# A change to a kernel

A Trainium2 kernel in raw Bass. Each change is traced through the code before it is run; then its result is given, and at the end why.

## The inputs

From the reference program:

~~~python
kernel_name = 'mk_conv_attn_hybrid_d2_conv_nchw128_r2_a4537f'
~~~

The reference program's inputs, by name, type and shape:

~~~text
x: float32 [4, 64, 32, 32]
L0_conv_ln1_w: float32 [64]
L0_conv_ln1_b: float32 [64]
L0_conv_qkv_w: float32 [192, 64]
L0_conv_proj_w: float32 [64, 64]
L0_conv_proj_b: float32 [64]
L0_conv_ln2_w: float32 [64]
L0_conv_ln2_b: float32 [64]
L0_conv_fc1_w: float32 [128, 64]
L0_conv_fc1_b: float32 [128]
L0_conv_fc2_w: float32 [64, 128]
L0_conv_fc2_b: float32 [64]
L1_attn_Wq: float32 [512, 64]
L1_attn_Wk: float32 [512, 64]
L1_attn_Wv: float32 [512, 64]
L1_attn_Wu: float32 [64, 512]
L1_attn_bu: float32 [64]
L1_ffn_W: float32 [64, 64]
L1_ffn_V: float32 [64, 64]
L1_ffn_gamma: float32 [64]
L1_ffn_beta: float32 [64]
~~~

## The kernel

This version passes the check below. Parts that the changes do not touch are left out, as marked.

~~~python
from contextlib import ExitStack
import concourse.bass as bass
from concourse import mybir
F32 = mybir.dt.float32
BF16 = mybir.dt.bfloat16
I32 = mybir.dt.int32
ALU = mybir.AluOpType
ACT = mybir.ActivationFunctionType
AX_X = mybir.AxisListType.X
P = 128
B, C, N = 4, 64, 1024
HALF = N // 2
H0 = 4
HD = C // H0
# ... lines 15 to 24 stand in the diff
UNITS = KT * 2
H1 = 8
W = 32
# ... lines 28 to 31 left out
GK = W + TQ
# ... lines 33 to 44 left out
UPB = UPS // 2
RC = HALF // STAGES
GSEL = 2
UPG = GU // GSEL
UQ = NG * TQ
M1_ROWS = GSEL * PARTS * UPG
MASKED = -1e30
# ... lines 52 to 56 left out
FIRSTS = (6, 0, 0)
WARM = sum(L - first for first in FIRSTS[:-1])
ALL_PASSES = 2 * CH
# ... lines 60 to 68 stand in the diff
def project_stages(b):
    return [*layernorm_stages(b, 1), ("project", b), ("split", b), ("project_v", b)]
def max_stages(b, half, units, done=0):
# ... lines 72 to 77 left out
def merged(main, other, start=0):
    room = [ROOM.get(name, 1.0) for name, *_ in other]
    cost = [0.0 if i < start else COST.get(name, 1.0) for i, (name, *_) in enumerate(main)]
    out, done, total, through = [], 0, 0.0, 0.0
# ... lines 82 to 91 left out
UNIFY_CUT = 3
# ... lines 93 to 101 left out
def window_stages(b):
# ... lines 103 to 116 left out
    if len(unify) > 1:
        at = out.index(("blk_out", b, UNIFY_CUT)) + 1
# ... lines 119 to 125 left out
    for half in range(2):
# ... lines 127 to 170 left out
def build(nc, a, out):
    with ExitStack() as ctx:
        def sb(name, shape, dt=F32):
            return ctx.enter_context(nc.sbuf_tensor(name, shape, dt))
        def sem(name):
            return ctx.enter_context(nc.semaphore(name))
# ... lines 177 to 180 left out
        for which, cols in (("first", FIRST), ("rest", REST), ("early", EARLY)):
            at = 0
# ... lines 183 to 188 left out
        t["wfc1"] = t["wfc1"].rearrange("p (a m) -> p a m", a=2)
# ... lines 190 to 197 left out
        X = sb("X", [P, B, HALF])
        ln_d = sb("ln_d", [P, HALF])
        ln_q = sb("ln_q", [P, HALF])
# ... lines 201 to 210 stand in the diff
        QX = [x[0:KQ + PARTS, :, :, :] for x in QX_all]
        KX = [x[0:KQ + PARTS, :, :, :] for x in KX_all]
        VT = [sb(f"VT{i}", [P, KT, H0, HP]) for i in range(2)]
        part_max = sb("part_max", [P, ROWS, 2])
        neg_max = sb("neg_max", [P, PARTS, ROWS])
        mx_hi = sb("mx_hi", [PARTS * ROWS, P], BF16)
        mx_rest = sb("mx_rest", [PARTS * ROWS, P])
        mx_mid = sb("mx_mid", [PARTS * ROWS, P], BF16)
        mx_part = sb("mx_part", [PARTS * ROWS, P], BF16)
        rlog = sb("rlog", [P, 2, HALF])
        probs = sb("probs", [P, 2, H0, HALF])
# ... lines 222 to 225 left out
        x1 = sb("x1", [P, HALF])
        hid = o_norm
# ... lines 228 to 233 left out
        xh = sb("xh", [P, HALF])
# ... lines 235 to 241 left out
        sel = z[:, :, :, :].rearrange("p i h q -> p (i h q)").bitcast(BF16)[:, 0:2 * PARTS * TERMS * C]
        sel = sel.rearrange("p (q r t m) -> p q r t m", q=2, r=PARTS, t=TERMS)
# ... lines 244 to 246 left out
        m1_mid = sb("m1_mid", [PARTS * 2 * UPG, GSEL, P], BF16)
# ... lines 248 to 253 left out
        y0n, ydiff = (x[:, 0:B * CH].rearrange("p (b c) -> p b c", b=B) for x in (ln_q, ln_l))
# ... lines 255 to 257 left out
        res = probs[:, 1, :, :]
        T = ctx.enter_context(nc.psum_tensor("T", [P, 3, 512], F32))
        O = ctx.enter_context(nc.psum_tensor("O", [P, 512], F32))
# ... lines 261 to 268 stand in the diff
            xp_pad xbd_cast z_mm z_copied z_cast tok_mm tok_copied
            sel_zero sel_done lay_mm lay_in lay_in2
            sw_mm sw_max m1_rep m1_t m1_h m1_r m1_m m1_done
            s1_mm p1_exp den1_mm den1_log rden1_done pv1_mm y1_done fin_mm x3_even x3_done
            wx_mm wx_copied bn_part bn_own bn_mm bn_mean bn_shift bn_sq bn_var bn_log bn_rstd bn_a bn_b bn_done
            gram_mm gram_sum gram_share ydiff_m pre_mm y_done ends_mm y0_moved y0_done ydiff_a ydiff_b
            dmax_t flag_a flag_b xpre_mm xy_done xends_mm xy0_done res_done xres_done out_done""".split()
# ... lines 276 to 284 stand in the diff
            r0, r1 = unify_rounds(b, i) if which == 4 else (0, STAGES)
            return slice(r0 * RC, r1 * RC)
        def ln_in(b, which, i):
            return {1: X[:, b, :], 2: x1[:, :], 3: x2s[b % 2][:, :], 4: x3[:, b, :]}[which][:, ln_cols(b, which, i)]
        def apart(b, which=2):
            return b == B - 1 and which in (2, 3)
        def ln_bufs(b, which, i=0):
            return {n: x[:, ln_cols(b, which, i)] for n, x in (last_ln if apart(b, which) else own_ln).items()}
        def ln_bank(b, which, i, k):
# ... lines 294 to 300 stand in the diff
                bank = R[:, k, :]
            return bank[:, ln_cols(b, which, i)]
        def chunks(b, i):
            c = ln_cols(b, 4, i)
            return slice(c.start // L, c.stop // L)
# ... lines 306 to 319 stand in the diff
            return (R[:, half, :] if q else (R[:, 2, :], O[:, :])[half])
        def v_bank(b):
            return R[:, 2 if b < 2 else 0, :]
# ... lines 323 to 326 left out
        def ring_count(name, b, *rest):
            if name == "scores":
                return "exp_done", (b * UNITS + rest[0]) * H0 + rest[1] + 1
# ... lines 330 to 332 left out
        banks = [T[:, 0, :], T[:, 1, :], T[:, 2, :], R[:, 3, :], R[:, 0, :], R[:, 1, :], R[:, 2, :]]
# ... lines 334 to 371 left out
        def rnn_bank(step, i):
            bank = (T[:, 0, :], T[:, 1, :], T[:, 2, :], R[:, 3, :])[2 * i + step % 2]
            return bank[:, 0:COLS].rearrange("p (b c) -> p b c", b=BR)
        own_ln = {"ln_d": ln_d[:, :], "ln_q": ln_q[:, :], "ln_l": ln_l[:, :], "ln_r": ln_r[:, :]}
        def run(stages):
            for name, *args in timeline:
                if name in stages:
                    stages[name](*args)
        block = ctx.enter_context(nc.Block())
        @block.sync
        def _(sp):
            def load_x(b0, b1, signal):
                for half in range(2):
                    sp.dma_start(X[half_rows(half), b0:b1, :],
                                 a["x"][b0:b1, :, half * HALF:(half + 1) * HALF].rearrange("b c n -> c b n")).then_inc(g[signal], 16)
            load_x(0, 1, "x0_in")
            sp.dma_start(pack["first"][:], a["first"]).then_inc(g["first_in"], 16)
            sp.dma_start(pack["early"], a["early"]).then_inc(g["early_in"], 16)
            sp.dma_start(pack["rest"][:], a["rest"]).then_inc(g["rest_in"], 16)
            load_x(1, B, "x_in")
            def relayout(b):
                if b == 0:
# ... lines 394 to 413 stand in the diff
                    sp.dma_start(QX[b % 2][KQ + p:KQ + p + 1, half, :, :].rearrange("o h (t n) -> o (h t) n", n=P),
                                 mx_part[p * ROWS:(p + 1) * ROWS, :]).then_inc(g["shift_in"], 16)
            run({"split": relayout, "max_parts": shift_rows})
            def store():
                for half in range(2):
                    sp.dma_start(out[:, :, half * HALF:(half + 1) * HALF].rearrange("b c n -> c b n"),
                                 res[half_rows(half), :, :]).then_inc(g["out_done"], 16)
            sp.wait_ge(g["res_done"], 1)
            store()
            sp.wait_ge(g["out_done"], 32)
            sp.wait_ge(g["flag_b"], 1)
            moved = sp.value_load(flag[0:1, 0:1])
            with sp.If(moved):
                sp.wait_ge(g["xres_done"], 1)
                store()
                sp.wait_ge(g["out_done"], 64)
        @block.gpsimd
        def _(pool):
            nc.gpsimd.memset(eps[:], 1e-5).then_inc(g["pool_fills"], 1)
            nc.gpsimd.memset(sel, 0.0).then_inc(g["sel_zero"], 1)
# ... lines 434 to 436 left out
            for i in range(2):
                nc.gpsimd.memset(VT[i][:, :, :, HD:HD + 1], 1.0).then_inc(g["pool_fills"], 1)
# ... lines 439 to 441 left out
            for i in range(2):
                pool.wait_ge(g["pool_fills"], 6 + i)
                nc.gpsimd.memset(KX[i][KQ:KQ + PARTS, :, :, :], 1.0).then_inc(g["pool_fills"], 1)
        @block.tensor
        def _(pe):
            mm = nc.tensor.matmul
            def keep_clock(n, src=zeros16, bank=T[:, 2, :]):
                for _ in range(n):
                    mm(bank, src[:, 0:P], src[:, 0:512], start=True, stop=True)
            def ln_mean(b, which, i):
                if which == 1 and b >= 3:
                    pe.wait_ge(g["wx_copied"], b - 2)
                elif which == 1 and b:
                    pe.wait_ge(g["qk_rst"], 2 * b)
# ... lines 456 to 461 stand in the diff
                elif which == 2:
                    pe.wait_ge(g["x1_done"], b + 1)
                elif which == 3:
# ... lines 465 to 471 stand in the diff
                if b == B - 1 and which in (3, 4) and i + 1 == (unify_parts(b) if which == 4 else 1):
                    keep_clock(5, ones16)
                pe.wait_ge(g["ln_sq"], ln_no(b, which, i) + 1)
                mm(ln_bank(b, which, i, 1), t["mean_c"], ln_bufs(b, which, i)["ln_q"], start=True, stop=True).then_inc(g["ln_var"], 1)
# ... lines 476 to 484 stand in the diff
                elif b >= 2:
                    pe.wait_ge(g["qk_rst"], 2 * b + 1)
                for j in range(QT):
                    last = mm(v_bank(b)[:, j * P:(j + 1) * P], x_ln[:, j * P:(j + 1) * P], t["wv"], start=True, stop=True)
                last.then_inc(g["v_mm"], 1)
            def relay(b, h):
# ... lines 491 to 495 left out
                    if h == 1:
                        pe.wait_ge(g["lay_in2"], 1)
                for k in range(PARTS):
# ... lines 499 to 512 stand in the diff
            def max_piece(b, half, i):
                h, rest = divmod(i, QT * 2)
# ... lines 515 to 521 stand in the diff
                    pe.wait_ge(g["lay_in"], laid(h, 2))
                    if h == 0:
                        pe.wait_ge(g["lay_in2"], 1)
                free = ring_free["max_piece", b, half, i]
                if free:
                    pe.wait_ge(g[free[0]], free[1])
                mm(ring["max_piece", b, half, i], QX[b % 2][0:KQ, half, h, nt * P:(nt + 1) * P], KX[b % 2][0:KQ, kh, h, :],
                   start=True, stop=True).then_inc(g["max_mm"], 1)
            def max_rows(b, half):
# ... lines 531 to 534 left out
                mm(ring["max_rows", b, half][0:PARTS * ROWS, 0:P], neg_max[:], t["ident"],
                   start=True, stop=True).then_inc(g["negmax_t"], 1)
            def scores(b, u, h):
                half, j = divmod(u, KT)
                if j == 0 and h == 0:
                    pe.wait_ge(g["shift_in"], 16 * PARTS * (2 * b + half + 1))
# ... lines 541 to 545 left out
            def values(b, u):
                half, j = divmod(u, KT)
                n = b * UNITS + u
                if u == 0:
                    pe.wait_ge(g["v_copied"], b + 1)
# ... lines 551 to 554 left out
                pe.wait_ge(g["exp_done"], H0 * (n + 1))
# ... lines 556 to 559 left out
            def den(b):
                pe.wait_ge(g["o_copied"], 2 * (b + 1))
                if b + 2 < B:
                    pe.wait_ge(g["qk_rst"], 2 * (b + 3))
                    pe.wait_ge(g["v_copied"], b + 3)
                elif not apart(b):
                    pe.wait_ge(g["wx_copied"], b)
                for half in range(2):
                    last = mm(pair(b)[:, half, :], t["den_select"], o_sb[:, half, :], start=True, stop=True)
                last.then_inc(g["den_mm"], 1)
            def proj(b):
                for half in range(2):
                    pe.wait_ge(g["o_normed"], 2 * b + half + 1)
# ... lines 573 to 581 stand in the diff
                for half in range(2):
                    last = mm(single(b)[half_rows(half), :], t["wfc2"], hid[:, half, :], start=True, stop=True)
                last.then_inc(g["fc2_mm"], 1)
# ... lines 585 to 587 left out
            def queries(b, h):
                if h == 0:
                    pe.wait_ge(g["ln_norm"], ln_no(b, 3) + 1)
# ... lines 591 to 594 left out
                mm(R[:, h % z_banks(b), :], abd[:, h, :], xn, start=True, stop=True).then_inc(g["z_mm"], 1)
# ... lines 596 to 605 left out
            def windows(b, r):
# ... lines 607 to 615 left out
                for k in range(2):
                    bank = win_bank(b, r)[:, k, :]
# ... lines 618 to 684 left out
            def unify(b, h0, i):
# ... lines 686 to 688 left out
                for odd in range(2):
                    for half in range(2):
                        last = mm(unify_bank(b, i, half)[half_rows(odd ^ half), r0 * RC:r1 * RC], gbd[half_rows(half), h0 + odd, half_rows(half)],
                                  y1[half_rows(half), h0 + odd, r0 * RC:r1 * RC], start=(h0 == 0), stop=(h0 + 2 == H1))
                if h0 + 2 == H1:
                    last.then_inc(g["fin_mm"], 1)
            def wx_(b, i):
                if i == 1:
                    keep_clock(7, ones16)
                pe.wait_ge(g["ln_norm"], ln_no(b, 4, i) + 1)
                mm(wx_bank(b, i), t["w_in"], ln_dst(b, 4, i), start=True, stop=True).then_inc(g["wx_mm"], 1)
            def products():
                pe.wait_ge(g["early_in"], 16)
# ... lines 702 to 707 stand in the diff
                                  t["w1q"][:, h, :], t["w1k"][:, h, :], start=True, stop=True)
                last.then_inc(g["abd_mm"], 1)
                for h in range(H1):
                    for half in range(2):
# ... lines 712 to 717 stand in the diff
            pe.wait_ge(g["first_in"], 16)
            run({"products": products, "ln_mean": ln_mean, "ln_var": ln_var, "project": project, "project_v": project_v,
                 "relay": relay, "max_piece": max_piece, "max_rows": max_rows, "scores": scores, "values": values, "den": den, "proj": proj, "fc1": fc1, "fc2": fc2, "keys": keys,
                 "queries": queries, "tokens": tokens, "windows": windows, "win_rows": win_rows, "blk_scores": blk_scores,
                 "blk_den": blk_den, "blk_pv": blk_pv, "unify": unify, "wx": wx_})
            keep_clock(3, ones16, O[:, :])
            pe.wait_ge(g["wx_copied"], WX_PARTS)
            keep_clock(4, ones16, O[:, :])
            pe.wait_ge(g["bn_own"], 1)
            mm(R[:, 0, 0:2], t["mean_all"], stat[:, 0:2], start=True, stop=True).then_inc(g["bn_mm"], 1)
            mm(R[:, 2, 0:P], t["v_rec"], t["v_rec"], start=True, stop=True).then_inc(g["gram_mm"], 1)
            keep_clock(10, ones16, O[:, :])
            pe.wait_ge(g["bn_done"], 1)
            def rnn_step(step, first, i, done, at):
                n = at + (step - first) * RUNNERS + i
                bank = rnn_bank(step, i)
# ... lines 734 to 738 left out
            at = 0
            for ps, first in enumerate(FIRSTS):
# ... lines 741 to 744 left out
                for step in range(first, L):
                    for i in range(RUNNERS):
                        rnn_step(step, first, i, g["y_done"], at).then_inc(g["pre_mm"], 1)
                at += (L - first) * RUNNERS
                pe.wait_ge(g["y_done"], at)
                mm(R[:, 0, 0:B], t["shift_half"], ys[:, L - 1, :, CH - 1], start=True, stop=True).then_inc(g["ends_mm"], 1)
            pe.wait_ge(g["ydiff_b"], 1)
            mm(R[0:1, 1, 0:P], stat[:, 12:13], t["ident"], start=True, stop=True).then_inc(g["dmax_t"], 1)
            pe.wait_ge(g["flag_b"], 1)
            moved = pe.value_load(flag[0:1, 0:1])
            with pe.If(moved):
                with pe.Fori(0, ALL_PASSES) as i:
# ... lines 757 to 760 left out
                    mm(R[:, 0, 0:B], t["shift_half"], ys[:, L - 1, :, CH - 1], start=True, stop=True).then_inc(g["xends_mm"], 1)
                    pe.wait_ge(g["xy0_done"], i + 1)
        @block.scalar
        def _(act):
# ... lines 765 to 771 stand in the diff
                A(buf["ln_l"], ln_bank(b, which, i, 1), ACT.Ln, bias=eps[:, 0:1]).then_inc(g["ln_log"], 1)
                act.wait_ge(g["ln_log"], ln_no(b, which, i) + 1)
                A(buf["ln_r"], buf["ln_l"], ACT.Exp, scale=-0.5).then_inc(g["ln_rstd"], 1)
            def project(b):
# ... lines 776 to 785 stand in the diff
                    act.wait_ge(g["pv_mm"], UNITS * (b - 1))
                for half in range(2):
                    last = A(VT[b % 2][:, half * QT:(half + 1) * QT, :, 0:HD],
                             v_bank(b).rearrange("p (j a h d) -> p a j h d", j=QT, a=2, h=H0)[:, half], ACT.Copy)
                last.then_inc(g["v_copied"], 1)
            def relay(b, h):
                for n, (q, half) in enumerate(((1, 0), (1, 1), (0, 0), (0, 1))):
                    if h or n != 1:
                        act.wait_ge(g["lay_mm"], 4 * h + n + 1)
                        A((QX, KX)[q][0][0:KQ, half, h, :], lay_bank(q, half)[0:KQ, :], ACT.Copy).then_inc(g["lay_in"], 1)
            def scores(b, u, h):
# ... lines 797 to 799 left out
                act.wait_ge(g["st_mm"], H0 * n + h + 1)
                A(probs[:, u % 2, h, :], ring["scores", b, u, h], ACT.Exp, scale=HD ** -0.5).then_inc(g["exp_done"], 1)
            def den(b):
                act.wait_ge(g["den_mm"], b + 1)
                A(recip_bufs(b)[0], pair(b), ACT.Ln).then_inc(g["den_log"], 1)
            def den_exp(b):
                act.wait_ge(g["den_log"], b + 1)
# ... lines 807 to 813 stand in the diff
                A(z[:, :, h, :], R[:, h % z_banks(b), :].rearrange("p (i q) -> p i q", q=W), ACT.Copy).then_inc(g["z_copied"], 1)
            def blk_scores(b, r):
                n = b * STAGES + r
# ... lines 817 to 819 left out
                A(p1[:, r % 2, :, :], s1_bank(b, r), ACT.Exp).then_inc(g["p1_exp"], 1)
            def blk_den(b, r):
# ... lines 822 to 825 left out
                A(rlog[:, :, :], den1_bank(b, r), ACT.Ln).then_inc(g["den1_log"], 1)
                act.wait_ge(g["den1_log"], n + 1)
                if r >= 2 or (r and b + 1 < B):
                    act.wait_ge(g["y1_done"], n - (b == B - 1))
                A(rden1(b, r), rlog[:, :, :], ACT.Exp, scale=-1.0).then_inc(g["rden1_done"], 1)
            def wx_(b, i):
# ... lines 832 to 837 stand in the diff
                    A(abd[half_rows(half), :, half_rows(half)],
                      R[half_rows(half), 2, :].rearrange("p (h m) -> p h m", h=H1),
                      ACT.Copy, scale=0.125).then_inc(g["abd_done"], 1)
                act.wait_ge(g["gbd_mm"], 1)
                for half in range(2):
# ... lines 843 to 848 stand in the diff
            act.wait_ge(g["first_in"], 16)
            for q in range(2):
                for i, r in enumerate(PART_OF_ROW[q]):
                    last = A(sel[:, q, r, i, :], t["eye"], ACT.Copy)
            last.then_inc(g["sel_done"], 1)
            run({"products": products, "relay": relay, "ln_square": ln_square, "ln_var": ln_var, "project": project, "project_v": project_v, "scores": scores, "den": den,
                 "den_exp": den_exp, "fc1": fc1, "queries": queries, "blk_scores": blk_scores, "blk_den": blk_den, "wx": wx_})
            act.wait_ge(g["bn_var"], 1)
            A(stat[:, 7:8], stat[:, 6:7], ACT.Ln, bias=eps[:, 0:1]).then_inc(g["bn_log"], 1)
            act.wait_ge(g["bn_log"], 1)
            A(stat[:, 8:9], stat[:, 7:8], ACT.Exp, scale=-0.5).then_inc(g["bn_rstd"], 1)
            nc.scalar.preload_act_table(ACT.Sigmoid)
            def states(step, i):
                return A(ys[:, step, i * BR:(i + 1) * BR, :], rnn_bank(step, i), ACT.Sigmoid)
# ... lines 863 to 875 left out
        def _(dve):
            TT, TS, STT = nc.vector.tensor_tensor, nc.vector.tensor_scalar, nc.vector.scalar_tensor_tensor
            def masks():
                dve.wait_ge(g["early_in"], 16)
                dve.wait_ge(g["rest_in"], 16)
                nc.vector.tensor_copy(win_mask[:], t["window_mask"][0:TQ, :])
# ... lines 882 to 914 stand in the diff
                    dve.wait_ge(g["lay_mm"], 2)
                    nc.vector.tensor_copy(KX[0][0:KQ, 1, 0, :], lay_bank(1, 1)[0:KQ, :]).then_inc(g["lay_in2"], 1)
            def max_piece(b, half, i):
                row, kh = divmod(i, 2)
                n = (2 * b + half) * PIECES + i
                dve.wait_ge(g["max_mm"], n + 1)
                nc.vector.tensor_reduce(part_max[:, row, kh:kh + 1], ring["max_piece", b, half, i], AX_X, ALU.max).then_inc(g["max_red"], 1)
            def max_neg(b, half):
                dve.wait_ge(g["max_red"], (2 * b + half + 1) * PIECES)
                for p in range(PARTS):
                    last = nc.vector.tensor_reduce(neg_max[:, p, :], part_max[:, :, :], AX_X, ALU.max, negate=True)
                last.then_inc(g["negmax"], 1)
            def max_rows(b, half):
                hn = 2 * b + half
                dve.wait_ge(g["negmax_t"], hn + 1)
                rows = ring["max_rows", b, half][0:PARTS * ROWS, 0:P]
                nc.vector.tensor_copy(mx_hi[:], rows).then_inc(g["mx_h"], 1)
                dve.wait_ge(g["mx_h"], hn + 1)
                STT(mx_rest[:], mx_hi[:], t["part_scale"][0:PARTS * ROWS, 2:3], rows, ALU.mult, ALU.add).then_inc(g["mx_r"], 1)
            def max_parts(b, half):
# ... lines 935 to 938 left out
                if hn:
                    dve.wait_ge(g["shift_in"], 16 * PARTS * hn)
                STT(mx_part[:], mx_mid[:], t["part_scale"][0:PARTS * ROWS, 3:4], mx_rest[:], ALU.mult, ALU.add).then_inc(g["mx_done"], 1)
            def values(b, u):
# ... lines 943 to 948 left out
                nc.vector.tensor_copy(o_sb[:, half, :], O[:]).then_inc(g["o_copied"], 1)
            def o_norm_(b, half):
# ... lines 951 to 953 left out
                _, first, step = (x[:, half, :] for x in recip_bufs(b))
                TT(step, pair(b)[:, half, :], first, ALU.mult).then_inc(g["den_prod"], 1)
                dve.wait_ge(g["den_prod"], n)
                STT(step, step, 2.0, first, ALU.subtract, ALU.mult, reverse0=True).then_inc(g["rden_new"], 1)
                dve.wait_ge(g["rden_new"], n)
# ... lines 959 to 965 stand in the diff
            def keys(b):
                dve.wait_ge(g["ln_norm"], ln_no(b, 3) + 1)
                nc.vector.tensor_copy(xp[C:P, 0:PAD], xp[0:C, HALF:HALF + PAD]).then_inc(g["xp_pad"], 1)
            def round_keys(b):
                dve.wait_ge(g["xp_pad"], b + 1)
                for half in range(2):
                    last = nc.vector.tensor_copy(xbd16[half_rows(half), half, :], xp[half_rows(half), :])
# ... lines 973 to 979 left out
            def tokens(b, r):
                dve.wait_ge(g["tok_mm"], b * TOKS + r + 1)
                nc.vector.tensor_copy(x_tok[:, r * PPT:(r + 1) * PPT, :],
                                      R[:, r, :].rearrange("p (k m) -> p k m", m=P)).then_inc(g["tok_copied"], 1)
# ... lines 984 to 994 left out
            def win_rows(b):
# ... lines 996 to 999 left out
                STT(m1_rest[:], m1_hi[:], t["part_scale"][rows1, 0:1], ps, ALU.mult, ALU.add).then_inc(g["m1_r"], 1)
            def win_parts(b):
# ... lines 1002 to 1004 left out
                STT(m1_part[rows1, :, :], m1_mid[:], t["part_scale"][rows1, 1:2], m1_rest[:], ALU.mult, ALU.add).then_inc(g["m1_done"], 1)
# ... lines 1006 to 1017 left out
            def unify(b, h0, i):
# ... lines 1019 to 1023 left out
                for half in range(2):
                    rows = half_rows(half)
                    STT(x3[rows, b, cols], unify_bank(b, i, half)[rows, cols], v["attn_b"][rows, :], x2s[b % 2][rows, cols],
                        ALU.add, ALU.add).then_inc(g["x3_even"], 1)
                for half in range(2):
                    rows = half_rows(half)
                    dve.wait_ge(g["x3_even"], 2 * (b + i) + half + 1)
                    last = TT(x3[rows, b, cols], x3[rows, b, cols], unify_bank(b, i, half)[half_rows(1 - half), cols], ALU.add)
                last.then_inc(g["x3_done"], 1)
            nc.vector.memset(abd[:], 0.0).then_inc(g["fills"], 1)
# ... lines 1034 to 1040 stand in the diff
                 "blk_out": blk_out, "unify": unify})
            dve.wait_ge(g["bn_part"], WX_PARTS)
            nc.vector.bn_aggr(stat[:, 0:2], bn_parts[:]).then_inc(g["bn_own"], 1)
            dve.wait_ge(g["bn_mm"], 1)
            TT(stat[:, 3:4], R[:, 0, 0:1], stat[:, 0:1], ALU.subtract).then_inc(g["bn_shift"], 1)
            TS(stat[:, 5:6], R[:, 0, 0:1], -1.0, None, ALU.mult).then_inc(g["bn_mean"], 1)
            dve.wait_ge(g["bn_shift"], 1)
            TT(stat[:, 4:5], stat[:, 3:4], stat[:, 3:4], ALU.mult).then_inc(g["bn_sq"], 1)
            dve.wait_ge(g["bn_sq"], 1)
            TT(stat[:, 6:7], R[:, 0, 1:2], stat[:, 4:5], ALU.add).then_inc(g["bn_var"], 1)
            dve.wait_ge(g["bn_rstd"], 1)
            TT(stat[:, 9:10], stat[:, 8:9], v["gamma"], ALU.mult).then_inc(g["bn_a"], 1)
            dve.wait_ge(g["bn_a"], 1)
            STT(stat[:, 10:11], stat[:, 5:6], stat[:, 9:10], v["beta"], ALU.mult, ALU.add).then_inc(g["bn_b"], 1)
            dve.wait_ge(g["bn_b"], 1)
            for steps in (wx[:, FIRSTS[0]:, :, :], wx[:, 0:FIRSTS[0], :, :]):
                flat = steps.rearrange("p s b c -> p (s b c)")
                TS(flat, flat, stat[:, 9:10], stat[:, 10:11], ALU.mult, ALU.add).then_inc(g["bn_done"], 1)
# ... lines 1059 to 1061 left out
            def new_starts(dst, last_sem):
                nc.vector.tensor_copy(dst[:, :, 1:CH], ys[:, L - 1, :, 0:CH - 1])
                nc.vector.tensor_copy(dst[:, :, 0], R[:, 0, 0:B]).then_inc(last_sem, 1)
            dve.wait_ge(g["gram_mm"], 1)
            nc.vector.tensor_reduce(stat[:, 11:12], R[:, 2, 0:P], AX_X, ALU.add, apply_absolute_value=True).then_inc(g["gram_sum"], 1)
            dve.wait_ge(g["gram_sum"], 1)
            TS(stat[:, 14:15], stat[:, 11:12], 1.0 / GRAM_LIMIT, None, ALU.mult).then_inc(g["gram_share"], 1)
# ... lines 1069 to 1078 left out
            TT(ydiff[:], y0n[:], y0[:], ALU.subtract).then_inc(g["ydiff_a"], 1)
# ... lines 1080 to 1083 left out
            STT(stat[:, 12:13], stat[:, 15:16], 1.0 / START_TOL, stat[:, 14:15], ALU.mult, ALU.max).then_inc(g["ydiff_b"], 1)
            dve.wait_ge(g["dmax_t"], 1)
            nc.vector.tensor_reduce(stat[0:1, 13:14], R[0:1, 1, 0:P], AX_X, ALU.max).then_inc(g["flag_a"], 1)
# ... lines 1087 to 1099 left out
def kernel(**inputs):
    import numpy as np
    import concourse.bacc as bacc
    from concourse.bass_utils import run_bass_kernel_spmd
    f = np.float32
    g = {k: np.asarray(x) for k, x in inputs.items()}
    def both(m):
        o = np.zeros((2 * m.shape[0], 2 * m.shape[1]), m.dtype)
        o[:m.shape[0], :m.shape[1]] = m
        o[m.shape[0]:, m.shape[1]:] = m
        return o
    def twice(x):
        return np.concatenate([x, x])
    pp = np.arange(P)
# ... lines 1114 to 1119 stand in the diff
    k = np.arange(GK)
    arr["window_mask"] = np.zeros((TQ, UPB * 2 * GK + P), f)
    for q in range(TQ):
        arr["window_mask"][q, :UPB * 2 * GK] = np.tile(np.where((k >= q) & (k - q < W), 0.0, MASKED), UPB * 2)
        arr["window_mask"][q, UPB * 2 * GK:] = pp % TQ == q
    arr["unit_tokens"] = np.zeros((M1_ROWS + UQ, P), f)
    arr["unit_tokens"][M1_ROWS:] = pp[None] % UQ == np.arange(UQ)[:, None]
    arr["unit_select"] = np.zeros((M1_ROWS + UQ, UPG, P), f)
    row = np.arange(M1_ROWS) % (2 * UPG)
    odd, key = pp // BK, pp % BK
    for pair in range(UPG // 4):
        for uu in range(2):
            for half in range(2):
                e = pair * 4 + uu * 2 + half
                arr["unit_select"][:M1_ROWS, e] = (row[:, None] % 2 == half) & (row[:, None] // 2 == pair * 4 + 2 * odd[None] + uu)
                q = uu * UQ + np.arange(UQ)[:, None]
                arr["unit_select"][M1_ROWS:, e] = np.where((key[None] >= q) & (key[None] - q < W), 0.0, MASKED)
    arr["block_ones"] = np.ones((P, C), f)
    arr["part_scale"] = np.stack([-(pp >= r).astype(f) for r in (2 * UPG, 4 * UPG, ROWS, 2 * ROWS)], 1)
    arr["x"] = np.ascontiguousarray(g["x"].reshape(B, C, N))
    wqkv = g["L0_conv_qkv_w"]
    turned = [wqkv[i * C:(i + 1) * C].reshape(H0, HD, C).transpose(1, 0, 2).reshape(C, C) for i in range(2)]
    arr["wq"], arr["wk"], arr["wv"] = both(turned[0].T), both(turned[1].T), both(wqkv[2 * C:].T)
    wp = np.zeros((P, C), f)
# ... lines 1144 to 1149 stand in the diff
    arr["wfc1"] = w1
    arr["wfc2"] = np.ascontiguousarray(g["L0_conv_fc2_w"].T)
    def padded(m):
        return np.concatenate([m, np.zeros_like(m)])
    for n, w in (("w1q", "L1_attn_Wq"), ("w1k", "L1_attn_Wk"), ("w1v", "L1_attn_Wv")):
        arr[n] = padded(np.ascontiguousarray(g[w].reshape(H1, C, C).transpose(1, 0, 2)))
    arr["w1u"] = padded(np.ascontiguousarray(g["L1_attn_Wu"].T.reshape(H1, C, C).transpose(1, 0, 2)))
    arr["w_in"] = both(g["L1_ffn_W"].T)
    arr["v_rec"] = both(g["L1_ffn_V"].T)
    vecs = {"ln1_w": "L0_conv_ln1_w", "ln1_b": "L0_conv_ln1_b", "proj_b": "L0_conv_proj_b", "ln2_w": "L0_conv_ln2_w",
            "ln2_b": "L0_conv_ln2_b", "fc2_b": "L0_conv_fc2_b", "attn_b": "L1_attn_bu", "gamma": "L1_ffn_gamma",
            "beta": "L1_ffn_beta"}
    arr["vectors"] = np.stack([g["L0_conv_fc1_b"] if n == "fc1_b" else twice(g[vecs[n]]) for n in VECTORS], 1)
    nc = bacc.Bacc("TRN2", target_bir_lowering=False, num_devices=1)
    arrays, aps = {"x": arr["x"]}, {}
    for which, cols in (("first", FIRST), ("rest", REST), ("early", EARLY)):
        arrays[which] = np.zeros((P, sum(cols.values())), f)
        at = 0
# ... lines 1168 to 1176 left out
~~~

## The check

Each version is built for the chip and then run in the instruction-level simulator with its race detector on. The run must end, and the outputs must be finite and agree with the reference within bounds. A version can fail by a data race, a semaphore race, a deadlock, NaN or inf, wrong values, a read of memory that it has not written, or a refusal by the build. The simulator fills memory that was never written with NaN and refuses most reads of bytes that still belong to an earlier tile. The race detector takes semaphore waits and drains, with what follows from them, as order. Queue order serves between TensorE's matmuls and transposes, except in the row-tile case below; on another engine it does not order a compute instruction's write after an earlier compute instruction's read, whatever the distance. It also counts as data races, when nothing orders them, two engines on one PSUM bank and 32-partition quadrant, reads included; two matmuls from different row tiles of one tiling mode into one bank and quadrant; and two Pool instructions in which different Q7 cores both read or both write the same 16 partitions, the cores being counted from each operand's start partition. A wait on an engine's compute instruction covers its earlier compute instructions. Most reads of SBUF or PSUM bytes last written under another tensor's name are refused, padding included.

## Change 1, to the kernel above

~~~diff
--- before.py
+++ after.py
@@ -15,10 +15,10 @@
 HP = P // H0
 KT = N // P
 PARTS = 3
-RUNS = (((0, 2), (1, 1), (2, 0)), ((0, 1), (1, 0)), ((0, 0),))
+RUNS = (((0, 0), (1, 1)), ((0, 1), (0, 2)), ((1, 0), (2, 0)))
 TERMS = sum(len(r) for r in RUNS)
 KQ = TERMS * HD
-PART_OF_ROW = (sum((tuple(q for q, _ in r) for r in RUNS), ()), sum((tuple(PARTS - 1 - k for _, k in r) for r in RUNS), ()))
+PART_OF_ROW = tuple(sum((tuple(term[q] for term in r) for r in RUNS), ()) for q in range(2))
 QT = KT // 2
 ROWS = H0 * QT
 PIECES = ROWS * 2
@@ -60,9 +60,9 @@
 START_TOL = 2.0 ** -18
 GRAM_LIMIT = 4.0
 VECTORS = ["ln1_w", "ln1_b", "proj_b", "ln2_w", "ln2_b", "fc1_b", "fc2_b", "attn_b", "gamma", "beta"]
-FIRST = {"mean_c": P, "vectors": len(VECTORS), "eye": C, "wq": P, "wk": P, "wv": P}
+FIRST = {"mean_c": P, "center": P, "vectors": len(VECTORS), "eye": C, "wq": P, "wk": P, "wv": P}
 REST = {"ident": P, "mean_all": P, "shift_half": P, "den_select": P, "window_mask": UPB * 2 * GK + P,
-        "block_ones": C, "unit_tokens": P, "part_scale": 4, "wproj": C, "wfc1": 2 * P, "wfc2": C, "w_in": P, "v_rec": P}
+        "block_ones": C, "unit_tokens": P, "part_scale": 4, "wproj": C, "wproj_c": P, "wfc1": 2 * P, "wfc2": C, "w_in": P, "v_rec": P}
 EARLY = {"w1q": H1 * C, "w1k": H1 * C, "w1v": H1 * C, "w1u": H1 * C, "unit_select": UPG * P}
 def layernorm_stages(b, which, i=0):
     return [(n, b, which, i) for n in ("ln_mean", "ln_square", "ln_var", "ln_scale")]
@@ -201,10 +201,12 @@
         ln_l = sb("ln_l", [P, HALF])
         ln_r = sb("ln_r", [P, HALF])
         x_ln = sb("x_ln", [P, HALF])
+        qk_bias = sb("qk_bias", [P, 2])
+        v_bias = sb("v_bias", [P, 1])
+        fc1_bias = sb("fc1_bias", [P, 1])
+        proj_bias = sb("proj_bias", [P, 1])
         qk_part = sb("qk_part", [P, 2, PARTS, HALF], BF16)
-        qk_rows = qk_part[:, :, :, :].rearrange("p q r n -> p (q r) n")
-        hi_rows = qk_rows[:, 0:2 * PARTS:2 * PARTS - 1, :]
-        mid_rows = qk_rows[:, 1:2 * PARTS - 1:2 * PARTS - 3, :]
+        hi_rows, mid_rows, lo_rows = (qk_part[:, :, r, :] for r in range(PARTS))
         qk_rest = sb("qk_rest", [P, 2, HALF])
         QX_all = [sb(f"QX{i}", [P, 2, H0, HALF], BF16) for i in range(2)]
         KX_all = [sb(f"KX{i}", [P, 2, H0, HALF], BF16) for i in range(2)]
@@ -261,8 +263,8 @@
         R = ctx.enter_context(nc.psum_tensor("R", [P, 4, 512], F32))
         scratch = nc.dram_tensor("qk_scratch", [B, 2, 2, PARTS, HD, H0, HALF], BF16, kind="Internal").ap()
         names = """x0_in first_in x_in rest_in early_in fills pool_fills unit_sel_done abd_mm gbd_mm abd_done
-            ln_mean ln_ctr ln_sq ln_var ln_log ln_rstd ln_norm ln_out
-            qk_mm v_mm qk_hi qk_rst qk_mid qk_lo qk_dram qk_in v_copied
+            ln_ctr ln_sq ln_var ln_log ln_rstd ln_norm
+            bias_mm bias_done fold_mm fold_done qk_mm v_mm qk_hi qk_rst qk_mid qk_lo qk_dram qk_in v_copied
             max_mm max_red negmax negmax_t mx_h mx_r mx_m mx_done shift_in
             st_mm exp_done pv_mm o_copied den_mm den_log rden_done den_prod rden_new o_normed proj_mm x1_done
             fc1_mm gelu_done fc2_mm x2_done
@@ -276,9 +278,10 @@
         g = {n: sem(n) for n in names}
         def half_rows(h):
             return slice(h * C, (h + 1) * C)
+        def qk_rows(q, half):
+            return half_rows(q ^ half)
         timeline = order_of_stages()
         lns = [a for name, *a in timeline if name == "ln_mean"]
-        affine = [a for a in lns if a[1] in (1, 2)]
         def ln_no(b, which, i=0):
             return lns.index([b, which, i])
         def ln_cols(b, which, i):
@@ -294,7 +297,7 @@
             if apart(b, which):
                 bank = T[:, k, :]
             elif which == 4 and i + 1 < unify_parts(b):
-                bank = R[:, 3, :]
+                bank = R[:, 3 - k, :]
             elif which == 4 and b == B - 1:
                 bank = T[:, k, :]
             else:
@@ -306,14 +309,17 @@
         def wx_bank(b, i):
             return R[:, 2 if i + 1 < unify_parts(b) else 1, :][:, ln_cols(b, 4, i)]
         def ln_dst(b, which, i=0):
+            if which < 3:
+                return x_ln[:, :]
             if which == 3:
                 return xn
-            return ln_bufs(b, which, i)["ln_d"] if which < 3 or (b, which) == (B - 2, 4) else xh[:, ln_cols(b, which, i)]
+            return ln_bufs(b, which, i)["ln_d"] if (b, which) == (B - 2, 4) else xh[:, ln_cols(b, which, i)]
         def pair(b):
             return T[:, 0:2, :] if apart(b) else R[:, 0:2, :]
         def single(b):
             return T[:, 2, :] if apart(b) else R[:, 0, :]
         LAID = 4 * H0 - 1
+        QK_READS = sum(len(r) // len({term[q] for term in r}) for r in RUNS for q in range(2))
         def laid(h, n):
             return 4 * h + n
         def lay_bank(q, half):
@@ -394,20 +400,23 @@
                     return
                 sp.wait_ge(g["qk_lo"], b + 1)
                 for half in range(2):
-                    sp.dma_start(scratch[b, half].rearrange("q r d h n -> (d h) (q r) n"),
-                                 qk_rows[half_rows(half), :, :]).then_inc(g["qk_dram"], 16)
-                sp.wait_ge(g["qk_dram"], 32 * b)
+                    for q in range(2):
+                        sp.dma_start(scratch[b, half, q].rearrange("r d h n -> (d h) r n"),
+                                     qk_part[qk_rows(q, half), half, :, :]).then_inc(g["qk_dram"], 16)
+                sp.wait_ge(g["qk_dram"], 64 * b)
                 if b >= 2:
                     sp.wait_ge(g["st_mm"], H0 * UNITS * (b - 1))
                 row = 0
                 for run_ in RUNS:
-                    rows = len(run_) * HD
                     for q, dst in enumerate((QX[b % 2], KX[b % 2])):
-                        p0 = run_[0][0] if q == 0 else PARTS - 1 - run_[0][1]
-                        sp.dma_start(dst[row:row + rows, :, :, :].rearrange("p a h n -> p a (h n)"),
-                                     scratch[b, :, q, p0:p0 + len(run_)].rearrange("a r d h n -> (r d) a (h n)")
-                                     ).then_inc(g["qk_in"], 16)
-                    row += rows
+                        parts = sorted({term[q] for term in run_})
+                        p0, n = parts[0], len(parts)
+                        for again in range(len(run_) // n):
+                            at = row + again * HD
+                            sp.dma_start(dst[at:at + n * HD, :, :, :].rearrange("p a h n -> p a (h n)"),
+                                         scratch[b, :, q, p0:p0 + n].rearrange("a r d h n -> (r d) a (h n)")
+                                         ).then_inc(g["qk_in"], 16)
+                    row += len(run_) * HD
             def shift_rows(b, half):
                 sp.wait_ge(g["mx_done"], 2 * b + half + 1)
                 for p in range(PARTS):
@@ -456,6 +465,7 @@
                     pe.wait_ge(g["x_in"], 32)
                     if b == 1:
                         pe.wait_ge(g["lay_in"], LAID)
+                        pe.wait_ge(g["fold_done"], 3)
                     elif b == 2:
                         for free in norm_free:
                             pe.wait_ge(g[free[0]], free[1])
@@ -465,7 +475,7 @@
                     pe.wait_ge(g["x2_done"], b + 1)
                 elif which == 4:
                     pe.wait_ge(g["x3_done"], b + 1 + i)
-                mm(ln_bank(b, which, i, 0), t["mean_c"], ln_in(b, which, i), start=True, stop=True).then_inc(g["ln_mean"], 1)
+                mm(ln_bank(b, which, i, 0), t["center"], ln_in(b, which, i), start=True, stop=True).then_inc(g["ln_ctr"], 1)
             def ln_var(b, which, i):
                 if which == 1 and b < 1:
                     keep_clock(5)
@@ -476,9 +486,17 @@
             def project(b):
                 if b < 1:
                     keep_clock(8)
-                pe.wait_ge(g["ln_out"], affine.index([b, 1, 0]) + 1)
-                mm(R[:, 0, :], t["wq"], x_ln[:], start=True, stop=True).then_inc(g["qk_mm"], 1)
-                mm(R[:, 1, :], t["wk"], x_ln[:], start=True, stop=True).then_inc(g["qk_mm"], 1)
+                    for half in range(2):
+                        for q, w in enumerate(("wq", "wk")):
+                            last = mm(R[qk_rows(q, half), 3 - half, 0:1], t[w][half_rows(half), half_rows(half)], v["ln1_b"][half_rows(half), :],
+                                      start=True, stop=True)
+                        last.then_inc(g["bias_mm"], 1)
+                pe.wait_ge(g["ln_norm"], ln_no(b, 1) + 1)
+                for half in range(2):
+                    for q, w in enumerate(("wq", "wk")):
+                        last = mm(R[qk_rows(q, half), half, :], t[w][half_rows(half), half_rows(half)], x_ln[half_rows(half), :],
+                                  start=True, stop=True)
+                    last.then_inc(g["qk_mm"], 1)
             def project_v(b):
                 if b == 1:
                     pe.wait_ge(g["abd_done"], 4)
@@ -499,14 +517,13 @@
                     if h == 0:
                         pe.wait_ge(*((g["qk_hi"], 2), (g["qk_mid"], 2), (g["qk_lo"], 1))[k])
                     for q in (1, 0):
-                        r = PARTS - 1 - k if q else k
                         if h == 0 and k == 0 and q == 0:
                             pe.wait_ge(g["v_copied"], 1)
                         if h == 0 and k == 0 and q == 1:
                             pe.wait_ge(g["qk_rst"], 2)
                         for half in range(2):
-                            rows = sel[half_rows(half), q, r, :, h:C:H0].rearrange("p t d -> p (t d)")
-                            last = mm(lay_bank(q, half)[0:KQ, :], rows, qk_rows[half_rows(half), PARTS * q + r, :],
+                            rows = sel[qk_rows(q, half), q, k, :, h:C:H0].rearrange("p t d -> p (t d)")
+                            last = mm(lay_bank(q, half)[0:KQ, :], rows, qk_part[qk_rows(q, half), half, k, :],
                                       start=(k == 0), stop=(k == PARTS - 1))
                             if k == PARTS - 1:
                                 last.then_inc(g["lay_mm"], 1)
@@ -515,7 +532,7 @@
                 nt, kh = divmod(rest, 2)
                 hn = 2 * b + half
                 if i == 0 and b:
-                    pe.wait_ge(g["qk_in"], 16 * 2 * len(RUNS) * b)
+                    pe.wait_ge(g["qk_in"], 16 * QK_READS * b)
                 elif i == 0 and half:
                     pe.wait_ge(g["lay_in"], LAID)
                 elif i % (QT * 2) == 0 and hn == 0:
@@ -573,9 +590,9 @@
                     last = mm(single(b)[half_rows(half), :], t["wproj"], o_norm[:, half, :], start=True, stop=True)
                 last.then_inc(g["proj_mm"], 1)
             def fc1(b):
-                pe.wait_ge(g["ln_out"], affine.index([b, 2, 0]) + 1)
-                for half in range(2):
-                    last = mm(pair(b)[:, half, :], t["wfc1"][:, half, :], x_ln[:], start=True, stop=True)
+                pe.wait_ge(g["ln_norm"], ln_no(b, 2) + 1)
+                for half in range(2):
+                    last = mm(pair(b)[:, half, :], t["wfc1"][half_rows(half), half, :], x_ln[half_rows(half), :], start=True, stop=True)
                 last.then_inc(g["fc1_mm"], 1)
             def fc2(b):
                 pe.wait_ge(g["gelu_done"], b + 1)
@@ -702,6 +719,8 @@
                 pe.wait_ge(g["rest_in"], 16)
                 pe.wait_ge(g["pool_fills"], 8)
                 pe.wait_ge(g["lay_in"], LAID)
+                mm(R[:, 1, 0:1], t["wv"], v["ln1_b"], start=True, stop=True)
+                mm(R[:, 1, 1:2], t["wfc1"][0:C, 0, :], v["ln2_b"][0:C, :], start=True, stop=True).then_inc(g["fold_mm"], 1)
                 for h in range(H1):
                     for half in range(2):
                         last = mm(R[half_rows(half), 2, h * C:(h + 1) * C],
@@ -712,6 +731,8 @@
                         last = mm(O[half_rows(half), h * C:(h + 1) * C],
                                   t["w1v"][:, h, :], t["w1u"][:, h, :], start=True, stop=True)
                 last.then_inc(g["gbd_mm"], 1)
+                pe.wait_ge(g["fold_done"], 1)
+                mm(R[:, 1, 2:3], t["wproj_c"], v_bias[:], start=True, stop=True).then_inc(g["fold_mm"], 1)
             pe.wait_ge(g["fills"], 1)
             keep_clock(7)
             pe.wait_ge(g["x0_in"], 32)
@@ -765,7 +786,7 @@
             A = nc.scalar.activation
             def ln_square(b, which, i):
                 act.wait_ge(g["ln_ctr"], ln_no(b, which, i) + 1)
-                A(ln_bufs(b, which, i)["ln_q"], ln_bufs(b, which, i)["ln_d"], ACT.Square).then_inc(g["ln_sq"], 1)
+                A(ln_bufs(b, which, i)["ln_q"], ln_bank(b, which, i, 0), ACT.Square).then_inc(g["ln_sq"], 1)
             def ln_var(b, which, i):
                 buf = ln_bufs(b, which, i)
                 act.wait_ge(g["ln_var"], ln_no(b, which, i) + 1)
@@ -776,10 +797,12 @@
                 if b == 1:
                     act.wait_ge(g["lay_mm"], 4 * H0)
                 elif b:
-                    act.wait_ge(g["qk_dram"], 32 * (b - 1))
-                for q in range(2):
-                    act.wait_ge(g["qk_mm"], 2 * b + q + 1)
-                    A(hi_rows[:, q, :], R[:, q, :], ACT.Copy).then_inc(g["qk_hi"], 1)
+                    act.wait_ge(g["qk_dram"], 64 * (b - 1))
+                else:
+                    act.wait_ge(g["bias_done"], 2)
+                for half in range(2):
+                    act.wait_ge(g["qk_mm"], 2 * b + half + 1)
+                    A(hi_rows[:, half, :], R[:, half, :], ACT.Identity, bias=qk_bias[:, half:half + 1]).then_inc(g["qk_hi"], 1)
             def project_v(b):
                 act.wait_ge(g["v_mm"], b + 1)
                 if b >= 2:
@@ -807,7 +830,7 @@
                 A(recip_bufs(b)[1], recip_bufs(b)[0], ACT.Exp, scale=-1.0).then_inc(g["rden_done"], 1)
             def fc1(b):
                 act.wait_ge(g["fc1_mm"], b + 1)
-                A(hid[:, :, :], pair(b), ACT.Gelu, bias=v["fc1_b"]).then_inc(g["gelu_done"], 1)
+                A(hid[:, :, :], pair(b), ACT.Gelu, bias=fc1_bias[:, 0:1]).then_inc(g["gelu_done"], 1)
                 nc.scalar.preload_act_table_set("natural_log_exp_and_others")
             def queries(b, h):
                 act.wait_ge(g["z_mm"], b * H1 + h + 1)
@@ -832,6 +855,9 @@
                 act.wait_ge(g["wx_mm"], b + 1 + i)
                 A(wx[:, :, b, chunks(b, i)], wx_bank(b, i).rearrange("p (c s) -> p s c", s=L), ACT.Copy).then_inc(g["wx_copied"], 1)
             def products():
+                act.wait_ge(g["fold_mm"], 1)
+                A(v_bias[:], R[:, 1, 0:1], ACT.Copy).then_inc(g["fold_done"], 1)
+                A(fc1_bias[:], R[:, 1, 1:2], ACT.Identity, bias=v["fc1_b"]).then_inc(g["fold_done"], 1)
                 act.wait_ge(g["abd_mm"], 1)
                 act.wait_ge(g["fills"], 2)
                 for half in range(2):
@@ -843,6 +869,8 @@
                     A(gbd[half_rows(half), :, half_rows(half)],
                       O[half_rows(half), :].rearrange("p (h m) -> p h m", h=H1),
                       ACT.Copy).then_inc(g["abd_done"], 1)
+                act.wait_ge(g["fold_mm"], 2)
+                A(proj_bias[:], R[:, 1, 2:3], ACT.Identity, bias=v["proj_b"]).then_inc(g["fold_done"], 1)
             act.wait_ge(g["pool_fills"], 5)
             nc.scalar.preload_act_table_set("natural_log_exp_and_others")
             act.wait_ge(g["sel_zero"], 1)
@@ -882,33 +910,35 @@
                 for gs in range(GSEL):
                     nc.vector.tensor_copy(m1_part[M1_ROWS:M1_ROWS + UQ, gs, :], t["unit_tokens"][M1_ROWS:M1_ROWS + UQ, :])
                 nc.vector.tensor_copy(unit_sel[:], t["unit_select"]).then_inc(g["unit_sel_done"], 1)
-            def ln_mean(b, which, i):
-                if which == 1 and b == 1:
-                    dve.wait_ge(g["x_in"], 32)
-                dve.wait_ge(g["ln_mean"], ln_no(b, which, i) + 1)
-                TT(ln_bufs(b, which, i)["ln_d"], ln_in(b, which, i), ln_bank(b, which, i, 0), ALU.subtract).then_inc(g["ln_ctr"], 1)
             def ln_scale(b, which, i):
                 buf = ln_bufs(b, which, i)
                 dve.wait_ge(g["ln_rstd"], ln_no(b, which, i) + 1)
                 if which == 3 and b:
                     dve.wait_ge(g["s1_mm"], STAGES * b)
-                TT(ln_dst(b, which, i), buf["ln_d"], buf["ln_r"], ALU.mult).then_inc(g["ln_norm"], 1)
+                dst, centered = ln_dst(b, which, i), ln_bank(b, which, i, 0)
                 if which < 3:
-                    dve.wait_ge(g["ln_norm"], ln_no(b, which, i) + 1)
-                    TS(x_ln[:], ln_dst(b, which), v[f"ln{which}_w"], v[f"ln{which}_b"], ALU.mult, ALU.add).then_inc(g["ln_out"], 1)
+                    last = STT(dst, centered, v[f"ln{which}_w"], buf["ln_r"], ALU.mult, ALU.mult)
+                else:
+                    last = TT(dst, centered, buf["ln_r"], ALU.mult)
+                last.then_inc(g["ln_norm"], 1)
             def project(b):
                 if b:
                     dve.wait_ge(g["qk_lo"], b)
-                for q in range(2):
-                    dve.wait_ge(g["qk_hi"], 2 * b + q + 1)
-                    TT(qk_rest[:, q, :], R[:, q, :], hi_rows[:, q, :], ALU.subtract).then_inc(g["qk_rst"], 1)
+                else:
+                    for half in range(2):
+                        dve.wait_ge(g["bias_mm"], half + 1)
+                        nc.vector.tensor_copy(qk_bias[:, half:half + 1], R[:, 3 - half, 0:1]).then_inc(g["bias_done"], 1)
+                    dve.wait_ge(g["bias_done"], 2)
+                for half in range(2):
+                    dve.wait_ge(g["qk_hi"], 2 * b + half + 1)
+                    STT(qk_rest[:, half, :], R[:, half, :], qk_bias[:, half:half + 1], hi_rows[:, half, :], ALU.add, ALU.subtract).then_inc(g["qk_rst"], 1)
             def split(b):
-                for q in range(2):
-                    dve.wait_ge(g["qk_rst"], 2 * b + q + 1)
-                    nc.vector.tensor_copy(mid_rows[:, q, :], qk_rest[:, q, :]).then_inc(g["qk_mid"], 1)
-                for q in range(2):
-                    dve.wait_ge(g["qk_mid"], 2 * b + q + 1)
-                    last = TT(qk_rows[:, 2 + q, :], qk_rest[:, q, :], mid_rows[:, q, :], ALU.subtract)
+                for half in range(2):
+                    dve.wait_ge(g["qk_rst"], 2 * b + half + 1)
+                    nc.vector.tensor_copy(mid_rows[:, half, :], qk_rest[:, half, :]).then_inc(g["qk_mid"], 1)
+                for half in range(2):
+                    dve.wait_ge(g["qk_mid"], 2 * b + half + 1)
+                    last = TT(lo_rows[:, half, :], qk_rest[:, half, :], mid_rows[:, half, :], ALU.subtract)
                 last.then_inc(g["qk_lo"], 1)
             def relay(b, h):
                 if h == 0:
@@ -959,7 +989,9 @@
                 TT(o_norm[:, half, :], o_sb[:, half, :], step, ALU.mult).then_inc(g["o_normed"], 1)
             def proj(b):
                 dve.wait_ge(g["proj_mm"], b + 1)
-                STT(x1[:], single(b), v["proj_b"], X[:, b, :], ALU.add, ALU.add).then_inc(g["x1_done"], 1)
+                if b == 0:
+                    dve.wait_ge(g["fold_done"], 3)
+                STT(x1[:], single(b), proj_bias[:], X[:, b, :], ALU.add, ALU.add).then_inc(g["x1_done"], 1)
             def fc2(b):
                 dve.wait_ge(g["fc2_mm"], b + 1)
                 STT(x2s[b % 2][:], single(b), v["fc2_b"], x1[:], ALU.add, ALU.add).then_inc(g["x2_done"], 1)
@@ -1034,7 +1066,7 @@
             nc.vector.memset(gbd[:], 0.0).then_inc(g["fills"], 1)
             dve.wait_ge(g["x0_in"], 32)
             dve.wait_ge(g["first_in"], 16)
-            run({"masks": masks, "relay": relay, "ln_mean": ln_mean, "ln_scale": ln_scale, "project": project, "split": split,
+            run({"masks": masks, "relay": relay, "ln_scale": ln_scale, "project": project, "split": split,
                  "o_norm": o_norm_, "round": round_keys, "wx": wx_part, "max_piece": max_piece, "max_neg": max_neg,
                  "max_rows": max_rows, "max_parts": max_parts, "values": values, "proj": proj, "fc2": fc2, "keys": keys,
                  "round_query": round_query, "tokens": tokens, "win_max": win_max, "win_rows": win_rows, "win_parts": win_parts,
@@ -1114,6 +1146,7 @@
     arr = {"ident": np.eye(P, dtype=f)}
     arr["eye"] = np.tile(np.eye(C, dtype=f), (2, 1))
     arr["mean_c"] = both(np.full((C, C), 1.0 / C, f))
+    arr["center"] = np.eye(P, dtype=f) - arr["mean_c"]
     arr["mean_all"] = (pp[:, None] % C == pp[None] % C).astype(f) / f(2)
     arr["shift_half"] = (pp[:, None] + C == pp[None]).astype(f)
     arr["den_select"] = (pp[:, None] == pp[None] // HP * HP + HD).astype(f)
@@ -1144,6 +1177,7 @@
     for h in range(H0):
         wp[h * HP:h * HP + HD] = g["L0_conv_proj_w"].T[h * HD:(h + 1) * HD]
     arr["wproj"] = wp
+    arr["wproj_c"] = both(g["L0_conv_proj_w"].T)
     w1 = np.zeros((P, 2, P), f)
     for half in range(2):
         w1[half * C:(half + 1) * C, half] = g["L0_conv_fc1_w"].T
~~~

### Trace

1. Hunks, in order.
- RUNS and PART_OF_ROW: the six (q part, k part) terms are regrouped.
- FIRST and REST: "center" and "wproj_c" are added.
- Four bias tiles are added. hi/mid/lo rows become `qk_part[:, :, r, :]`, whose middle index is now half.
- Semaphores: ln_mean and ln_out go; bias_mm, bias_done, fold_mm and fold_done come.
- `qk_rows(q, half)` is `half_rows(q ^ half)`; `affine` goes.
- ln_bank: early which-4 parts use `R[:, 3 - k, :]`. ln_dst gives x_ln for which < 3. QK_READS is added.
- sync: four scratch writes per b and a variable number of reads.
- PE: ln_mean uses "center", with a fold_done wait at b = 1. project gains bias matmuls into banks R3 and R2; relay, max_piece, fc1 and products change.
- ACT: Square from PSUM, Identity with bias, the fold copies.
- DVE: ln_mean goes; ln_scale, project, split and proj change.
- Host: center and wproj_c arrays.

2. Terms. The old k storage was reversed (`PARTS - 1 - k`), so old (0,0) meant hi·hi. The new sets are {(0,0),(1,1)}, {(0,1),(0,2)}, {(1,0),(2,0)}, the same six products. PART_OF_ROW gives q = 0,1,0,0,1,2 and k = 0,1,1,2,0,0.
 - DMA reads: run 0 gives 1+1. Run 1 has q parts {0}, so n = 1 with two repeats, and k parts {1,2}, so one: 2+1. Run 2 gives 1+2. The sum is 8.
 - QK_READS computes 2//2+2//2 + 2//1+2//2 + 2//2+2//1 = 8. The max_piece wait `16 * QK_READS * b` matches.
 - Rows advance by 2·HD per run, with `at = row + again * HD`, covering 6·16 = 96 = KQ. Consistent.

3. Scratch writes: 2 halves × 2 q × 16 = 64 per b. The sync wait is `64 * b`, b counting from 1. ACT at b = 2 waits `64 * (b - 1)` = 64, covering b = 1's transfers before hi is overwritten. Closed by that wait.

4. Are the split matmuls in project safe across row tiles? Half 0 uses input partitions 0–63 and writes bank R0 on both partition halves. Half 1 uses 64–127 and writes R1. Each bank sees one row tile. In relay, the `qk_rows(q, half)` rows are 0, 64, 64, 0 for banks R2, O, R0, R1 respectively, again one row tile each. fc1 likewise has one half per bank of pair(b). sel is filled on all 128 partitions by `A(sel[:, q, r, i, :], t["eye"], ACT.Copy)`.

5. Operands. `STT(dst, centered, v[...], buf["ln_r"], ...)` has one PSUM tensor input and one SBUF tensor, as does the qk_rest STT. The Trainium skill allows VectorE one PSUM tensor input, so both are legal. The bias matmul is K = 64, M = 64, N = 1 and reads `v["ln1_b"]`, loaded with the first pack, for which PE waits first_in.

6. Does the centered bank survive until ln_scale? For LN 1, R0 holds the centered values and R1 the variance. PE's next write to R0 is in project, after `pe.wait_ge(g["ln_norm"], ln_no(b, 1) + 1)`, which ln_scale raises. For LN 2, fc1 has the same wait. For early which-4 parts, R2 now receives the variance, and its other users lie partly in left-out lines, so that one is not settled here.

7. ln_q and ln_r reuse. ACT's Square waits ln_ctr, now raised by PE, whose queue has already passed the previous LN's ln_norm wait (project for LN 1, fc1 for LN 2). DVE's previous read of ln_r is covered by that. The removed DVE x_in wait is covered through PE's x_in wait and the later chain.

8. Bias banks, first trip (b = 0). PE runs:
 - ln_mean, ln_var, keep_clock(8) into T2;
 - half 0: two matmuls into `R[..., 3, 0:1]`, bias_mm = 1;
 - half 1: two matmuls into `R[..., 2, 0:1]`, bias_mm = 2;
 - `wait_ge(ln_norm, 1)`;
 - four projection matmuls into R0 and R1, qk_mm = 2.
 DVE runs ln_scale (ln_norm = 1), then project: it waits bias_mm 1 and copies from R3; waits bias_mm 2 and runs `tensor_copy(qk_bias[:, half:half + 1], R[:, 3 - half, 0:1])` with half = 1, a read of R2 column 0 on all 128 partitions, raising bias_done to 2.
 The read is properly after the bias write. What next writes R2?

9. v_bank(0) is R[:, 2, :], since b < 2. project_v on PE for b = 0: the printed branches are `if b == 1` (abd_done) and `elif b >= 2` (qk_rst), so b = 0 takes no wait. It then writes `v_bank(b)[:, j * P:(j + 1) * P]`, j = 0..3, the whole of bank R2, column 0 included.
 Is there any PE wait after the DVE copy? The last is ln_norm ≥ 1. The copy stands after ln_scale on DVE, so that increment does not cover it. bias_done is waited on only by ACT's project and DVE's project, not by PE.

10. Could the left-out stage order put a covering PE stage between project(0) and project_v(0)? project_stages lists project, split, project_v, and split has no PE body. relay(0) waits v_copied 1 at q = 0, which needs v_mm from project_v(0), so it comes later. ln_mean(1) waits lay_in 15 and products waits lay_in too, both behind relay. max_piece reads QX and KX, which relay fills. project_v itself has no x_ln wait for b = 0 and so relies on the one in project(0). No printed stage able to stand in that gap orders DVE's copy.

11. Hence PE's write of R2 and DVE's read of R2 are unordered. They share bytes (column 0), and also one bank and quadrants. The Trainium skill's PSUM page says the hardware neither arbitrates nor stalls and raises a collision. Timing may favour the small copy, since four 512-column matmuls precede project_v, but distance is not order to the detector. R3's copy has no such near writer: project(0)'s four projection matmuls and project_v(0) leave R3 alone.

12. Folds. products writes R1 columns 0 and 1 after lay_in 15. DVE's read of R1 in relay precedes via lay_in2. ACT raises fold_done 1 and 2, PE then uses v_bias, and the third increment is waited on by ln_mean(1) and proj(0). The cycle is acyclic: PE's fold_done 1 wait follows the fold_mm 1 that ACT awaits first. wproj_c has K = 128 and doubled weights as laid out by `both`, giving one product per half. Values agree.

13. Weighing: everything traced for values and counts agrees. The certain fault is the missing order between DVE's copy of R2 column 0 and project_v(0)'s overwrite of R2, present on every schedule and early in the run. The which-4 use of R2 is only open. Forecast: a data race on PSUM bank R2.

Verdict before the run: it fails with a data race (chance of passing: 6 in 100).

### Result

The version failed with a data race.

~~~text
PsumBankConflict: PSUM bank conflict (core 0): PE WRITE(R) and the earlier DVE READ(R) both use PSUM bank 6, partitions 0-31, and nothing orders them: the earlier instruction is DVE instruction #5 and engine PE is only synchronized with DVE instructions through #3.
Prior Instruction I-4616 : DVE TensorCopy wait:S[bias_mm]>=2 out=[dt.float32@qk_bias_set+1:[[2, 128], [1, 1]]] in=[dt.float32@R_set+1024:[[2048, 128], [1, 1]]]  update:S[bias_done]++1
Current Instruction I-202 :  PE Matmult out=[dt.float32@R_set+1024:[[2048, 128], [1, 128]]] in=[dt.float32@s_first_set+586:[[714, 128], [1, 128]], dt.float32@x_ln_set:[[512, 128], [1, 128]]] start_tensor_calc=True stop_tensor_calc=True tile_size=(128, 128) tile_position=(0, 0) 
~~~

## Trying a fix

Steps 8 to 11 found it: DVE instruction #5 copies R2 column 0, PE's project_v(0) overwrites bank 6, and PE is synchronized only through #3. PE must await bias_done 2. Likewise, products writes R1 column 2 after fold_done 1, while ACT's fc1_bias copy, fold_done 2, still reads R1.

~~~diff
--- before.py
+++ after.py
@@ -503,4 +503,6 @@
                 elif b >= 2:
                     pe.wait_ge(g["qk_rst"], 2 * b + 1)
+                else:
+                    pe.wait_ge(g["bias_done"], 2)
                 for j in range(QT):
                     last = mm(v_bank(b)[:, j * P:(j + 1) * P], x_ln[:, j * P:(j + 1) * P], t["wv"], start=True, stop=True)
@@ -732,5 +734,5 @@
                                   t["w1v"][:, h, :], t["w1u"][:, h, :], start=True, stop=True)
                 last.then_inc(g["gbd_mm"], 1)
-                pe.wait_ge(g["fold_done"], 1)
+                pe.wait_ge(g["fold_done"], 2)
                 mm(R[:, 1, 2:3], t["wproj_c"], v_bias[:], start=True, stop=True).then_inc(g["fold_mm"], 1)
             pe.wait_ge(g["fills"], 1)
~~~

Once `ln_scale` has raised ln_norm 1, which PE awaits before project_v(0), both bias copies need only bias_mm 2, which PE also raises before project_v(0), so the new wait orders the R2 overwrite without a cycle. ACT raises fold_done 2 after fold_mm 1 and before it waits abd_mm, so the second wait also ends. No count changes. The remaining risk is the variance of early which-4 parts in R2, whose neighbours stand partly in left-out lines; a pass is still the likelier outcome. Chance of passing: 80 in 100.

The patched version passed the check.

The run confirms that the patched version passes the check, with the bias read and the `project_v` write of R2 now ordered; it was not run on a chip. The wait for `fold_done` 2 was not tested alone. PE may no longer run `project_v(0)` beside the bias copies. Putting half 1 of the bias in O would mend R2 too: `relay` writes O after `qk_rst` 2.

## Why change 1 failed

The deciding rule, in the check's text and the Trainium skill's PSUM page, concerns two engines on one PSUM bank and quadrant, and it covers both faults: different columns of one bank do not keep them apart. In the kernel before the change, no printed stage reads R2 before `project_v` at b = 0 writes it. On a chip an overlap would raise PSUM_COLLISION or spoil the bias; whether the timing ever overlaps was not run.

The trace in hindsight. Steps 8 to 10 decided it, and they hold. Step 10 leaned on the left-out timeline, and the result bears it out. Step 12 has PE use v_bias after fold_done 1 and 2, an order that the wait for 1 does not give, and it tested the fold semaphores only for a cycle. PE's `wait_ge(g["fold_done"], 1)` covers the ACT read of R1 column 0, not the read of column 1 after it. No run of the failing version reached this second fault; the patched version waits for 2. Step 6's open doubt about the which-4 banks is settled for the checker by the patched version, which passes with them unchanged.

To carry over. When a small result is parked in a PSUM bank for another engine to copy out, find the next matmul into that bank and quadrant and check that PE has awaited an increment made by that copy, by a later compute instruction or drain of its engine, or by an instruction of another engine that waits ordered after the copy. An increment from an earlier instruction of the copying engine does not cover it.
